# A change to a kernel

A Trainium2 kernel in Tile. Each change is traced through the code before it is run; then its result is given, and at the end why.

## The inputs

From the reference program:

~~~python
kernel_name = 'mk_gnn_preln_d1_gnn_r8_1a4c0d'
_drawn_inputs = setup_inputs
def setup_inputs(seed: int=0):
    np.random.seed(seed)
    _w = jnp.asarray
    def _rec_inputs():
        import jax
        import jax.numpy as jnp
        _gk = jax.random.key(seed)
        x = -0.0005121 + 1.001 * jax.random.normal(jax.random.fold_in(_gk, 1), (6250, 64), jnp.float32)
        _s = jax.random.randint(jax.random.fold_in(_gk, 2), (100000,), 0, 6250, jnp.int32)
        _d = jax.random.randint(jax.random.fold_in(_gk, 3), (100000,), 0, 6250, jnp.int32)
        _loop = jnp.arange(6250, dtype=jnp.int32)
        src = jnp.concatenate([_s, _d, _loop])
        dst = jnp.concatenate([_d, _s, _loop])
        _o = jnp.argsort(dst, stable=True)
        src = src[_o]
        dst = dst[_o]
        edge_attr_64 = -8.16379e-05 + 0.999858 * jax.random.normal(jax.random.fold_in(_gk, 12), (206250, 64), jnp.float32)
        return (x, src, dst, edge_attr_64)
    x, src, dst, edge_attr_64 = _rec_inputs()
    def _L0_gnn_setup():
        import jax, jax.numpy as jnp
        import numpy as np
        N_NODES = 6250
        N_EDGES = 200000
        HID = 64
        key = jax.random.key(seed)
        ks = jax.random.split(key, 8)
        node_feat = jax.random.normal(ks[0], (N_NODES, HID), dtype=jnp.float32)
        edge_feat = jax.random.normal(ks[1], (N_EDGES, HID), dtype=jnp.float32)
        src = jax.random.randint(ks[2], (N_EDGES,), 0, N_NODES, dtype=jnp.int32)
        dst = jax.random.randint(ks[3], (N_EDGES,), 0, N_NODES, dtype=jnp.int32)
        s1 = 1.0 / np.sqrt(HID)
        s2 = 1.0 / np.sqrt(2 * HID)
        W1 = jax.random.uniform(ks[4], (HID, 2 * HID), jnp.float32, -s1, s1)
        b1 = jax.random.uniform(ks[5], (2 * HID,), jnp.float32, -s1, s1)
        W2 = jax.random.uniform(ks[6], (2 * HID, HID), jnp.float32, -s2, s2)
        b2 = jax.random.uniform(ks[7], (HID,), jnp.float32, -s2, s2)
        return {'node_feat': node_feat, 'edge_feat': edge_feat, 'src': src, 'dst': dst, 'W1': W1, 'b1': b1, 'W2': W2, 'b2': b2}
    _L0_gnn_all = _L0_gnn_setup()
    _L0_gnn_in = {k: v for k, v in _L0_gnn_all.items() if k in ('W1', 'b1', 'W2', 'b2')}
    del _L0_gnn_all
    return {'x': x, 'src': src, 'dst': dst, 'edge_attr_64': edge_attr_64, 'L0_gnn_W1': _L0_gnn_in['W1'], 'L0_gnn_b1': _L0_gnn_in['b1'], 'L0_gnn_W2': _L0_gnn_in['W2'], 'L0_gnn_b2': _L0_gnn_in['b2']}
def setup_inputs(seed=0):
    import zlib
    import numpy as np
    out = dict(_drawn_inputs(seed))
    spreads = {}
    factors = {'L0_gnn_b1': 7.07, 'L0_gnn_b2': 3.761}
    for name, (base, spread) in spreads.items():
        noise = np.random.default_rng([zlib.crc32(name.encode()), seed]).standard_normal(out[name].shape)
        drawn = base * np.exp(spread * noise) if base else spread * noise
        out[name] = jnp.asarray(drawn.astype(out[name].dtype))
    for name, factor in factors.items():
        out[name] = (out[name] * factor).astype(out[name].dtype)
    return out
~~~

## The kernel

This version passes the check below. Parts that the changes do not touch are left out, as marked.

~~~python
from contextlib import ExitStack
import concourse.bass as bass
import concourse.tile as tile
from concourse import mybir
from concourse.bass import ds
from concourse.masks import make_identity
from concourse._compat import with_exitstack
F32 = mybir.dt.float32
BF16 = mybir.dt.bfloat16
I32 = mybir.dt.int32
F32R = mybir.dt.float32r
I16 = mybir.dt.int16
AF = mybir.ActivationFunctionType
OP = mybir.AluOpType
AX = mybir.AxisListType
PSUM = bass.MemoryType.PSUM
P = 128
N = 6250
E = 206250
D = 64
HID = 128
EPS = 1e-5
NP = 126
J = 8
G = -(-E // (P * J))
GN = 256
# ... lines 27 to 36 left out
QP = 32
assert WQ <= QP and JQ * QP == 128 and QS[-1] + WQ == CN
# ... lines 39 to 41 left out
GP = 18
PQ = 4
PK = J // PQ
GA = G - GP
# ... lines 46 to 51 left out
NX = 14
BT = 84
BN = V * BT
NH = BN // 2
NW = 23
NWIN = NW * BT - NX
NS = NWIN * V
IC = -(-NWIN // P)
NB = NW - (NS - N) // BN
SB = 8
ST_SECOND = SB * (BT // 6) + (BT - NX) // 6
# ... lines 63 to 67 left out
STEPS = BT // ST
assert STEPS % 2 == 0
# ... lines 70 to 72 left out
assert NC * CN == NS and NH % CN == 0 and CV * V == CN and NX * V % CN == 0 and ST_SECOND == SB * STEPS + (BT - NX) // ST
RC = P // JQ
NT = -(-NC // RC)
L1 = 256
NR = GN * P * J // L1 // P
QA = 96
assert QA > GA // 2
# ... lines 80 to 83 left out
WORDS_US = 2.9
LAND_US = 4.0
NEED_P = N - 31 * GP - 6
# ... lines 87 to 90 left out
def gnn_kernel(ctx: ExitStack, tc: tile.TileContext, x, src_t, dst_t, dst_g, edge, w1, b1, w2, b2, out):
    nc = tc.nc
    start = [b * BN - (NX * V if b > SB else 0) for b in range(NB)] + [N]
    pairs = [(start[b + 1] - start[b]) // 2 for b in range(NB)]
    assert max(pairs) == NP and 2 * sum(pairs) == N
    consts = ctx.enter_context(tc.tile_pool(name="consts", bufs=1))
    dram = ctx.enter_context(tc.tile_pool(name="dram", bufs=1, space=bass.MemoryType.DRAM))
    ps = ctx.enter_context(tc.tile_pool(name="ps", bufs=2, space=PSUM))
    work = ctx.enter_context(tc.tile_pool(name="work", bufs=2))
    small = ctx.enter_context(tc.tile_pool(name="small", bufs=1))
    table = dram.tile([HI * P, D], F32, name="table")
    packed = dram.tile([QA * 2 * P * J, 1], I32, name="packed")
    agg = ring = None
    keys = consts.tile([P, 2, NWIN + NX, 2], BF16, name="keys")
    h2 = consts.tile([P, HI, 2 * D], F32R, name="h2")
    late = ctx.enter_context(tc.tile_pool(name="late", bufs=1))
    pools = {n: tc.tile_pool(name=n, bufs=1, reuse_waits="tile", side=side) for n, side in
             (("early", "right"), ("sums", "right"), ("lists", "left"), ("ring", "left"))}
    early = pools["early"].__enter__()
# ... lines 110 to 114 left out
    def open_sums():
        nonlocal agg
        pools["early"].__exit__(None, None, None)
        agg = ctx.enter_context(pools["sums"]).tile([P, ACOLS], F32, name="sums")
    def clear_sums(k, n=4):
        a, z = k * ACOLS // n, (k + 1) * ACOLS // n
        nc.scalar.activation(agg[:, a:z], zero.to_broadcast([P, z - a]), AF.Copy)
# ... lines 122 to 124 left out
    nc.sync.dma_start(firsts_i.unsqueeze(2), dst_g.rearrange("q h (r k) -> q (h r) k", k=L1)[:, :, 0:1])
# ... lines 126 to 129 left out
    firstp_i = early.tile([1, GP * PQ], I32, name="firstp_i")
    nc.scalar.dma_start(firstp_i.rearrange("o (q r k) -> o q r k", r=2 * PQ, k=1),
                        dst_g.rearrange("q h (r k) -> q (h r) k", k=PK * P)[GA // 2:G // 2, :, 0:1].unsqueeze(0))
    xl = early.tile([P, HI + 1, D], F32, name="xl")
# ... lines 134 to 140 left out
    ones = consts.tile([P, P], F32, name="ones")
    nc.vector.memset(ones, 1.0)
    onesb = small.tile([P, P], BF16, name="onesb")
    nc.vector.memset(onesb, 1.0)
# ... lines 145 to 148 left out
    HW = V * P
    iota_hw = small.tile([P, IC + 1], F32, name="iota_hw")
    nc.gpsimd.iota(iota_hw, pattern=[[HW, IC + 1]], base=0, channel_multiplier=0,
                   allow_small_or_imprecise_dtypes=True)
    iota_v = pr.tile([P, P], F32, name="iota_v")
    nc.gpsimd.iota(iota_v, pattern=[[V, P]], base=-HW, channel_multiplier=0,
                   allow_small_or_imprecise_dtypes=True)
    nfirst = small.tile([P, IC], F32, name="nfirst")
    nc.gpsimd.iota(nfirst, pattern=[[HW, IC]], base=0, channel_multiplier=V,
# ... lines 158 to 163 stand in the diff
    nc.gpsimd.iota(iota, pattern=[[1, WR]], base=0, channel_multiplier=0,
                   allow_small_or_imprecise_dtypes=True)
    iota_lo = consts.tile([P, P], BF16, name="iota_lo")
    nc.gpsimd.iota(iota_lo, pattern=[[1, P]], base=0, channel_multiplier=0,
                   allow_small_or_imprecise_dtypes=True)
    iota_key = consts.tile([P, K + 1], BF16, name="iota_key")
    nc.gpsimd.memset(iota_key[:, K:], -1.0)
    nc.gpsimd.iota(iota_key[:, :K], pattern=[[1 << KEY_BITS, V], [1, HI]], base=0, channel_multiplier=0,
                   allow_small_or_imprecise_dtypes=True)
    edge_w = small.tile([P, 5], F32, name="edge_w")
    for k, of in enumerate((1.0 - WQ, 0.5, WQ - 0.5, SPAN - 0.5, float(WQ - W))):
        nc.gpsimd.memset(edge_w[:, k:k + 1], of)
    needed = small.tile([1, GP], F32, name="needed")
    nc.gpsimd.iota(needed, pattern=[[31, GP]], base=NEED_P, channel_multiplier=0,
# ... lines 178 to 182 left out
    row_n = early.tile([1, RC, JQ], F32, name="row_n")
# ... lines 184 to 188 left out
    iota_wr = consts.tile([P, W], F32, name="iota_wr")
    for q in range(PQ):
        nc.gpsimd.iota(iota_wr[q * QP:(q + 1) * QP, :], pattern=[[1, W]], base=0, channel_multiplier=-1,
                       allow_small_or_imprecise_dtypes=True)
    select = consts.tile([P, CN], F32, name="select")
    nc.gpsimd.memset(select, 1.0)
    for q in range(JQ):
        part = select[q * QP:(q + 1) * QP, :]
        nc.gpsimd.affine_select(part, part, pattern=[[1, CN]], compare_op=OP.is_equal, fill=0.0, base=-QS[q],
                                channel_multiplier=-1)
        nc.gpsimd.affine_select(part, part, pattern=[[0, CN]], compare_op=OP.is_ge, fill=0.0, base=WQ - 1,
                                channel_multiplier=-1)
    below = small.tile([P, P], BF16, name="below")
    nc.gpsimd.affine_select(below, onesb, pattern=[[1, P]], compare_op=OP.is_gt, fill=0.0,
# ... lines 203 to 208 left out
    nc.vector.tensor_tensor(from_hw, firsts.unsqueeze(2).to_broadcast([P, NR, IC + 1]),
                            iota_hw.unsqueeze(1).to_broadcast([P, NR, IC + 1]), op=OP.is_ge)
    n_hw = small.tile([P, NR], F32, name="n_hw")
    nc.vector.tensor_reduce(n_hw, from_hw, AX.X, OP.add)
    rest = small.tile([P, NR], F32, name="rest")
    nc.vector.scalar_tensor_tensor(rest, n_hw, -float(HW), firsts, op0=OP.mult, op1=OP.add)
    in_hw = pr.tile([P, NR, IC], BF16, name="in_hw")
    nc.vector.tensor_tensor(in_hw, from_hw[:, :, :IC], from_hw[:, :, 1:], op=OP.subtract)
    less = pr.tile([P, NR, P], BF16, tag="less", name="less")
    nc.vector.tensor_tensor(less, rest.unsqueeze(2).to_broadcast([P, NR, P]),
                            iota_v.unsqueeze(1).to_broadcast([P, NR, P]), op=OP.is_lt)
    pf = ps.tile([P, IC], F32, tag="po", name="pf", bufs=1)
# ... lines 221 to 223 left out
    row = small.tile([P, IC], F32, name="row")
    nc.vector.tensor_scalar(row, pf, float(P * NR - 1), 0.0, op0=OP.add, op1=OP.max)
# ... lines 226 to 228 left out
    nc.vector.tensor_scalar(middle, row, float(L1), float(L1 // 2), op0=OP.mult, op1=OP.add)
    nhalf = small.tile([P, IC], F32, name="nhalf")
    nc.vector.tensor_scalar(nhalf, nfirst, -1.0, 0.5, op0=OP.mult, op1=OP.add)
    def gather(rows, source, index, op=OP.bypass):
        nc.gpsimd.indirect_dma_start(out=rows, out_offset=None, in_=source,
# ... lines 234 to 237 left out
    def fetch_row(i):
        rows_of[i] = early.tile([P, L1], I32, name="rows", bufs=6)
        gather(rows_of[i], dst_g.rearrange("q h (r k) -> (q h r) k", k=L1), row_i[:, i:i + 1])
    def seek(i0, n):
        for i in range(i0, i0 + n):
            inrow = early.tile([P, L1], BF16, name="inrow", bufs=2)
            nc.scalar.activation(inrow, rows_of[i], AF.Sign, bias=nhalf[:, i:i + 1], accum_out=first[:, i, 1:2])
    def place(i0, n):
        to = first[:, i0:i0 + n, 0]
        nc.vector.scalar_tensor_tensor(to, first[:, i0:i0 + n, 1], -0.5, middle[:, i0:i0 + n],
                                       op0=OP.mult, op1=OP.add)
        nc.vector.tensor_scalar(first_i[:, i0:i0 + n], to, float(EA), None, op0=OP.min)
    rel = consts.tile([P, NT * RC, JQ, JP], BF16, name="rel")
    rel_p = consts.tile([P, GP, PQ, PK], F32, name="rel_p")
    off_p = consts.tile([P, GP], F32, name="off_p")
    base_i = consts.tile([1, G], I32, name="base_i")
    row2 = small.tile([P, G], F32, name="row2")
# ... lines 255 to 259 left out
    def chunk_starts(c0, c1, tag="po", bufs=1):
        px = ps.tile([P, GN], F32, tag=tag, name="pstart", bufs=bufs)
        for i in range(IC):
            a, z = max(-(-i * P // CV), c0), min(-(-(i + 1) * P // CV), c1)
            if a < z:
                nc.tensor.matmul(px[:1, a - c0:z - c0], first[:, i, 0:1], begins[:, a:z], start=True, stop=True)
        nc.scalar.activation(starts[:, c0:c1], px[:1, :c1 - c0], AF.Copy)
    def chunk_rows(c0, c1):
        s = starts[:, c0:c1]
        nc.vector.tensor_scalar(s, s, float(G * P * J - CE), None, op0=OP.min)
        nc.vector.tensor_copy(starts_i[:, c0:c1], s)
    def chunk_columns(t0, t1, tag="po", bufs=1):
        px = ps.tile([P, NT + 1], F32, tag=tag, name="pcols", bufs=bufs)
        n = (t1 - t0) * RC
        assert n <= JP * RC
        quarters = late.tile([P, JP * RC, JQ], F32, tag="dstq", bufs=2, name="quarters")[0:1, :n]
        nc.vector.tensor_tensor(quarters, starts[:, t0 * RC:t1 * RC].unsqueeze(2).to_broadcast([1, n, JQ]),
                                row_e.unsqueeze(1).to_broadcast([1, n, JQ]), op=OP.add)
        rows = [(t, quarters[:, (t - t0) * RC:(t - t0 + 1) * RC, :]) for t in range(t0, t1)]
        if t0 == 0:
            rows.append((NT, row_n))
        for t, of in rows:
            nc.tensor.matmul(px[:, t:t + 1], of.rearrange("o c q -> o (c q)"), ones[0:1, 0:1], start=True, stop=True)
        for a, z in ((t0, t1),) + (((NT, NT + 1),) if t0 == 0 else ()):
            nc.scalar.activation(cols[:, a:z], px[:, a:z], AF.Copy)
    def chunk_index(t0, t1):
        of = cols[:, t0:t1]
# ... lines 287 to 291 left out
        dsts[t] = late.tile([P, CQ], I32, tag="dstq", bufs=2, name="dstq")
        gather(dsts[t], dst_g.rearrange("q h (k o) -> (q h k) o", o=1), cols_i[:, t:t + 1])
    def chunk_nodes(t):
        dst = dsts.pop(t)
        relq = dst.bitcast(F32)
        nc.vector.tensor_scalar(relq, dst, cols[:, NT:], float(CN * RC * t), op0=OP.subtract, op1=OP.subtract)
        nc.vector.scalar_tensor_tensor(relq, iota_q, cols[:, t:t + 1], relq, op0=OP.subtract, op1=OP.max)
        known["n", t] = relq
    def chunk_turn(t):
        relq = known.pop(("n", t)).rearrange("r (p k) -> r k p", k=JP)
        pt = ps.tile([P, JP, P], F32, tag="po", name="pdst", bufs=1)
        for k in range(JP):
            nc.tensor.transpose(pt[:, k, :], relq[:, k, :], ident)
        nc.scalar.activation(rel[:, t * RC:(t + 1) * RC].rearrange("p c q k -> p (c q) k"),
                             pt.rearrange("p k r -> p r k"), AF.Copy)
    feats = {}
    bases = {}
    bank = ps.tile([P, GB * D], F32, name="bank", bufs=1)
# ... lines 310 to 314 left out
    assert sum(n for _, _, n in units) == NC
    unplaced = [sum(1 for unit in units if unit[0] == b) for b in range(NW)]
    def load(u):
# ... lines 318 to 320 left out
        at = nc.values_load_multi_w_load_instructions(
# ... lines 322 to 329 left out
    def chunk_hot(u):
# ... lines 331 to 351 left out
    def chunk_place(u):
        b, c, n = units[u]
        of = by_node.pop(u)
# ... lines 355 to 360 left out
    def add_sums():
        for g, placed in to_add:
            for b in range(GB):
                done_at[g + b] = max(made)
                half = slice(b * D, (b + 1) * D)
                to = agg[half, ds(bases.pop(g + b), W)]
                nc.vector.tensor_tensor(to, to, placed[half, :], op=OP.add)
        to_add.clear()
    def hot_groups(g):
        hot = work.tile([P, GB, J, WQ], F32, tag="hot", name="hotp")
        r = rel_p[:, g - GA:g - GA + GB].rearrange("p b q k -> p (b q k)")
        nc.vector.tensor_tensor(hot.rearrange("p b j w -> p (b j) w"),
                                r.unsqueeze(2).to_broadcast([P, GB * J, WQ]),
                                iota[:, :WQ].unsqueeze(1).to_broadcast([P, GB * J, WQ]), op=OP.is_equal)
        return hot
    def sum_groups(g, hot, tiles):
        for b in range(GB):
            for k in range(PK):
                for q in range(PQ):
                    j = q * PK + k
                    nc.tensor.matmul(bank[q * QP:q * QP + WQ, b * D:(b + 1) * D], hot[:, b, j, :],
                                     tiles[b][:, j, :], start=(k == 0), stop=(k == PK - 1))
        by_node["h", g] = work.tile([P, GB, D], F32, name="by_group", bufs=1)
        nc.scalar.activation(by_node["h", g].rearrange("p b d -> p (b d)"), bank, AF.Copy)
    def place_groups(g):
        of = by_node.pop(("h", g))
        placed = ps.tile([P, W], F32, tag="po", name="placed", bufs=1)
        sel = work.tile([P, GB, W], F32, name="sel", bufs=1)
        nc.vector.tensor_tensor(sel, iota_wr.unsqueeze(1).to_broadcast([P, GB, W]),
                                off_p[:, g - GA:g - GA + GB].unsqueeze(2).to_broadcast([P, GB, W]), op=OP.is_equal)
        for b in range(GB):
            nc.tensor.matmul(placed[b * D:(b + 1) * D, :], of[:, b, :], sel[:, b, :], start=True, stop=True)
        sum_p = work.tile([P, W], F32, name="sum_p", bufs=2)
        nc.scalar.activation(sum_p, placed, AF.Copy)
# ... lines 395 to 401 left out
    stat = late.tile([P, 4, HI], F32, name="stat")
# ... lines 403 to 405 left out
    def wide(a, h0, h1):
        return a[:, h0:h1].unsqueeze(2).to_broadcast([P, h1 - h0, D])
    def norm_mean():
        nc.vector.tensor_reduce(mean, xh, AX.X, OP.add)
        nc.vector.tensor_scalar(mean, mean, 1.0 / D, None, op0=OP.mult)
    def norm_center(k):
        h0, h1 = thirds[k]
        nc.vector.tensor_tensor(xh[:, h0:h1], xh[:, h0:h1], wide(mean, h0, h1), op=OP.subtract)
        part = pr.tile([P, h1 - h0, D], F32, name=f"square{k}")
        nc.scalar.activation(part, xh[:, h0:h1], AF.Square)
        squares[k] = part
    def norm_var(k):
        h0, h1 = thirds[k]
        nc.vector.tensor_reduce(var[:, h0:h1], squares.pop(k), AX.X, OP.add)
    def norm_root():
        nc.vector.tensor_scalar(var, var, 1.0 / D, EPS, op0=OP.mult, op1=OP.add)
        nc.scalar.activation(t, var, AF.Sqrt)
    def norm_scale():
        nc.vector.reciprocal(rs, t)
        nc.vector.tensor_tensor(t, rs, rs, op=OP.mult)
        nc.vector.tensor_tensor(t, t, var, op=OP.mult)
        nc.vector.tensor_scalar(t, t, -0.5, 1.5, op0=OP.mult, op1=OP.add)
        nc.vector.tensor_tensor(rs, rs, t, op=OP.mult)
    def norm_h(k):
        h0, h1 = thirds[k]
        nc.vector.scalar_tensor_tensor(xh[:, h0:h1], xh[:, h0:h1], 0.0, wide(rs, h0, h1), op0=OP.max, op1=OP.mult)
        nc.sync.dma_start(table.rearrange("(l h) d -> l h d", l=P)[:, h0:h1, :], xh[:, h0:h1])
        nc.scalar.activation(h2[:, h0:h1, :D], xh[:, h0:h1], AF.Copy)
    def norm_low(k):
        h0, h1 = thirds[k]
        nc.vector.tensor_tensor(h2[:, h0:h1, D:], xh[:, h0:h1], h2[:, h0:h1, :D], op=OP.subtract)
# ... lines 437 to 439 left out
    nc.scalar.activation(srcf, src, AF.Copy)
    srcv = srcf.rearrange("p (q h j) -> p q h j", h=2, j=J)
    for h in range(2):
        pt = ps.tile([P, J, P], F32, tag="pc", name="psrc")
        for j in range(J):
            nc.tensor.transpose(pt[:GA // 2, j, :], srcv[:, :, h, j], ident)
        nc.scalar.activation(srcl[:GA // 2, h].rearrange("q p j -> q j p"), pt[:GA // 2], AF.Copy)
    firstp = early.tile([1, GP, PQ], F32, name="firstp")
    nc.vector.tensor_copy(firstp.rearrange("o g q -> o (g q)"), firstp_i)
    pe = ps.tile([P, 2, GP], F32, tag="po", name="pe", bufs=1)
    nc.tensor.matmul(pe[:, 0, :], ones[0:1, :], firstp[:, :, 0], start=True, stop=True)
    for q in range(PQ):
        nc.tensor.matmul(pe[q * QP:(q + 1) * QP, 1, :], ones[0:1, :QP], firstp[:, :, q], start=True, stop=True)
    nc.scalar.activation(row2[:, GA:], pe[:, 0, :], AF.Copy)
    nc.vector.tensor_tensor(off_p, pe[:, 1, :], row2[:, GA:], op=OP.subtract)
# ... lines 455 to 461 left out
    seek(0, 6)
    norm_mean()
    place(0, 3)
    for i in range(6, 11):
        fetch_row(i)
    for k in range(3):
        norm_center(k)
        seek(6 + k, 1)
    place(3, 3)
    for k in range(3):
        norm_var(k)
    norm_root()
    nbase = small.tile([P, IC], F32, name="nbase")
    nc.vector.tensor_scalar(nbase, nfirst, float(1 << KEY_BITS), None, op0=OP.mult)
    w1s = consts.tile([P, HID], F32, name="w1s")
    nc.sync.dma_start(w1s[:D, :], w1)
    nc.sync.dma_start(w1s[D:, :], w1)
    w2s = consts.tile([HID, D], F32, name="w2s")
# ... lines 480 to 499 stand in the diff
    nc.sync.dma_start(dst_s, dst_g.rearrange("q h (r k) -> (q h r) k", k=PK * P)[GA * PQ:G * PQ, :])
    src_p = consts.tile([P, GP, PQ, PK], I32, name="src_p")
    def by_quarters():
        px = ps.tile([P, PQ, GP, PK], F32, tag="po", name="psrcq", bufs=1)
# ... lines 504 to 511 stand in the diff
        nc.vector.tensor_scalar(index, index, P - 1, None, op0=OP.bitwise_and)
        nc.vector.scalar_tensor_tensor(to, index, float(HI), tmp, op0=OP.mult, op1=OP.add)
    def find_groups():
        nc.vector.tensor_scalar(base_i[:, GA:], row2[0:1, GA:], 0.0, float(N - 1), op0=OP.max, op1=OP.min)
# ... lines 516 to 523 stand in the diff
        pt = ps.tile([P, PK, GP * PQ], F32, tag="po", name="pgrp", bufs=1)
        for k in range(PK):
            nc.tensor.transpose(pt[:, k, :], rel_s[:, k], ident[:GP * PQ, :GP * PQ])
        nc.scalar.activation(rel_p.rearrange("p g q k -> p (g q) k"), pt.rearrange("p k r -> p r k"), AF.Copy)
    behind = small.tile([P, IC], F32, name="behind")
    words_of = {}
    def fetch_words(i0, n, p, index):
        words_of[i0] = late.tile([P, 2, SLOTS + 1], I32, name="words", bufs=2)
        for i in range(n):
            gather(words_of[i0][:p, i, :], packed[:, :], index[i])
    def fetch_pair(i0):
        n = min(2, IC - i0)
        fetch_words(i0, n, P, [first_i[:, i:i + 1] for i in range(i0, i0 + n)])
    unpacked = {}
    def unpack(i0, n, p, base):
        words = words_of.pop(i0)
        klo = late.tile([P, 2, SLOTS], I32, name="klo")
        khi = late.tile([P, 2, SLOTS + 1], I32, name="khi")
        nc.vector.tensor_scalar(klo[:p, :n], words[:p, :n, :SLOTS], P - 1, None, op0=OP.bitwise_and)
        nc.vector.tensor_scalar(khi[:p, :n], words[:p, :n], LO_BITS, None, op0=OP.logical_shift_right)
        klof = late.tile([P, 2, SLOTS], BF16, name="klof")
        nc.scalar.activation(klof[:p, :n], klo[:p, :n], AF.Copy)
        khif = late.tile([P, 2, SLOTS + 1], BF16, name="khif")
        nc.vector.tensor_tensor(khif[:p, :n], khi[:p, :n], base.unsqueeze(2).to_broadcast([p, n, SLOTS + 1]),
                                op=OP.subtract)
        unpacked[i0] = klof, khif
    def turn(i0, n, p, cols):
        klof, khif = unpacked.pop(i0)
        pk = ps.tile([P, 2, 2, P], F32, tag="po", name="pk", bufs=1)
# ... lines 553 to 556 left out
        for a, z, col in cols:
            nc.scalar.activation(keys[:, :, col:col + z - a, :],
                                 pk[:, :, a:z].unsqueeze(3).to_broadcast([P, 2, z - a, 2]), AF.Copy)
        if i0 < IC:
            nc.scalar.activation(behind[:, i0:i0 + n], khif[:, :n, SLOTS], AF.Copy)
# ... lines 562 to 564 left out
    def turn_pair(i0):
        n = min(2, IC - i0)
        end = min(n * P, NWIN - i0 * P)
        mid = min(max((SB + 1) * BT - NX - i0 * P, 0), end)
        turn(i0, n, P, [(a, z, i0 * P + a + o) for a, z, o in ((0, mid, 0), (mid, end, NX)) if a < z])
    second_n = consts.tile([1, NX], I32, name="second_n")
    second_b = small.tile([NX, 1], F32, name="second_b")
    def second_flags():
        fl = small.tile([P, 3, IC], F32, name="fl")
        rank, tmp, one = (fl[:, k, :] for k in range(3))
        flag = small.tile([P, IC], BF16, name="flag")
        nc.vector.tensor_scalar(tmp, behind, 0.0, None, op0=OP.is_ge)
        nc.vector.scalar_tensor_tensor(flag, behind, float(SPAN), tmp, op0=OP.is_lt, op1=OP.mult)
        nc.vector.tensor_scalar(first[:, :, 2], first[:, :, 0], float(SLOTS), float(EA), op0=OP.add, op1=OP.min)
        nc.vector.tensor_scalar(first[:, :, 1], nbase, float(SPAN), None, op0=OP.add)
        nc.vector.tensor_scalar(one, nfirst, float(DUMP), None, op0=OP.subtract)
        prk = ps.tile([P, IC], F32, tag="po", name="prk", bufs=1)
        nc.tensor.matmul(prk, below, flag, start=True, stop=False)
        for i in range(IC - 1):
            nc.tensor.matmul(prk[:, i + 1:], onesb, flag[:, i:i + 1].to_broadcast([P, IC - 1 - i]),
                             start=False, stop=(i == IC - 2))
        nc.scalar.activation(rank, prk, AF.Copy)
        return lambda: second_ranks(flag, rank, one)
    def second_ranks(flag, rank, one):
        nc.vector.scalar_tensor_tensor(rank, rank, 1.0, flag, op0=OP.add, op1=OP.mult)
        pick = late.tile([P, IC, NX], F32, tag="dstq", bufs=2, name="pick")
        nc.vector.tensor_tensor(pick, rank.unsqueeze(2).to_broadcast([P, IC, NX]),
                                iota[:, 1:NX + 1].unsqueeze(1).to_broadcast([P, IC, NX]), op=OP.is_equal)
        pxn = ps.tile([P, 2 + NX], F32, tag="po", name="pxn", bufs=1)
        px, pn = pxn[:, :2], pxn[:, 2:]
        second = small.tile([NX, 2 + NX], F32, name="second")
        for i in range(IC):
            nc.tensor.matmul(px[:NX, :], pick[:, i, :], first[:, i, 1:3], start=(i == 0), stop=(i == IC - 1))
        for i in range(IC):
            nc.tensor.matmul(pn[:1, :], one[:, i:i + 1], pick[:, i, :], start=(i == 0), stop=(i == IC - 1))
        nc.scalar.activation(second[:, :2], px[:NX, :], AF.Copy)
        nc.scalar.activation(second[:1, 2:], pn[:1, :], AF.Copy)
        return lambda: second_words(second)
    def second_words(second):
        second_i = small.tile([NX, 1], I32, name="second_i")
        nc.vector.tensor_copy(second_i, second[:, 1:2])
        nc.vector.tensor_scalar(second_b, second[:, 0:1], float(SPAN), None, op0=OP.subtract)
        nc.vector.tensor_scalar(second_n, second[:1, 2:], float(DUMP), float(DUMP), op0=OP.add, op1=OP.min)
        queue.insert(0, (WORDS_US / 2, lambda: fetch_words(IC, 1, NX, [second_i[:, :]])))
    CHECKS = 3
# ... lines 610 to 612 left out
    def outside(n):
        which, k = divmod(n, 2)
        a = (rel_p.rearrange("p g q k -> p (g q k)"), off_p)[which]
        over = late.tile([P, CQ], F32, tag="dstq", bufs=2, name="over")[:, :a.shape[1]]
        nc.scalar.activation(over, a, AF.Relu, scale=1.0 if k else -1.0,
                             bias=edge_w[:, 4 * which:4 * which + 1] if k else 0.0, accum_out=bad[:, n:n + 1])
    def inside(n):
# ... lines 620 to 623 left out
        of = a[:, i * m:(i + 1) * m]
        over = late.tile([P, 2 * CQ], BF16, tag="dstq", bufs=2, name="over")[:, :of.shape[1]]
        at = bad[:, 4 + (which * CHECKS + i) * 2 + k:][:, :1]
        nc.scalar.activation(over, of, AF.Sign, scale=-1.0 if k else 1.0,
                             bias=edge_w[:, (1, 3 - which)[k]:(2, 4 - which)[k]], accum_out=at)
    def limits():
        nc.vector.tensor_reduce(sums_bad[:, :2], bad[:, :4].rearrange("p (n k) -> p n k", k=2), AX.X, OP.add)
        nc.vector.tensor_reduce(sums_bad[:, 2:], bad[:, 4:4 + 4 * CHECKS].rearrange("p (n k) -> p n k", n=2),
                                AX.X, OP.add)
        nc.vector.tensor_tensor(needed, row2[0:1, GA:], needed, op=OP.is_lt)
        nc.vector.tensor_reduce(found[:, 4:5], needed, AX.X, OP.max)
        pb = ps.tile([P, 4], F32, tag="po", name="pb", bufs=1)
        nc.tensor.matmul(pb, ones, sums_bad, start=True, stop=True)
        nc.scalar.activation(found[:, :4], pb[:1, :], AF.Copy)
    odd_i = small.tile([1, 1], I32, name="odd_i")
    def limits_found():
        nc.vector.tensor_scalar(found[:, 0:2], found[:, 0:2], 0.0, None, op0=OP.is_gt)
        nc.vector.tensor_scalar(found[:, 2:4], found[:, 2:4], 2.0 * EA, None, op0=OP.not_equal)
        nc.vector.tensor_reduce(found[:, 5:6], found[:, :5], AX.X, OP.add)
# ... lines 643 to 648 left out
    def count(b, s):
# ... lines 650 to 652 left out
        if r == 0:
            n = min(ST * (1 if n == 0 else R - 1 if n < R else R), NW * BT - t)
            hots[:] = [work.tile([P, R * ST, P], BF16, name="hot_lo"),
                       work.tile([P, R * ST, K + 1], BF16, name="hot_key")]
            for k, (hot, iota_k) in enumerate(zip(hots, (iota_lo, iota_key))):
                m = hot.shape[2] // 2
                nc.vector.tensor_tensor(
                    hot[:, :n].rearrange("p t (m o) -> p t m o", o=2),
                    iota_k.rearrange("p (m o) -> p m o", o=2).unsqueeze(1).to_broadcast([P, n, m, 2]),
                    keys[:, k, t:t + n, :].unsqueeze(2).to_broadcast([P, n, m, 2]), op=OP.is_equal)
# ... lines 663 to 665 left out
        pc = ps.tile([P, 2, 512], F32, tag="pc", name="pc")
        for j in range(ST):
            k, m = divmod(j, ST // 2)
            nc.tensor.matmul(pc[:, k, m * K:(m + 1) * K], hot_lo[:, j, :], hot_key[:, j, :K],
                             start=True, stop=True)
        half, i = divmod(s, STEPS // 2)
        nc.scalar.activation(
            ring[:, (2 * b + half) % 3, :, i * ST * V:(i + 1) * ST * V].rearrange("p h (k m) -> p h k m", k=2),
            pc[:, :, :ST // 2 * K].rearrange("p k (m h) -> p h k m", h=HI), AF.Copy)
    def open_pv(b):
        pvs[b] = [ps.tile([P, 512], F32, tag="pv", name="pv")[:, :BN], 0]
    def multiply(b, upto):
# ... lines 678 to 680 left out
        assert upto < HI or unplaced[b] == 0
        a, z = sorted(((2 * b) % 3, (2 * b + 1) % 3))
        of = ring[:, a:z + 1:z - a]
        for h in range(done, upto):
            nc.tensor.matmul(pv.rearrange("p (k n) -> p k n", k=2), h2[:, h, :], of[:, :, h, :],
                             start=(h == 0), stop=(h == HI - 1))
        pvs[b][1] = max(done, upto)
    tail = work.tile([P, NX * V], F32, name="tail", bufs=1)
    def add_products(b):
        pv, done = pvs.pop(b)[:2]
        assert done == HI
        n = BN - (NX * V if b == SB else 0)
        for a, z in ((0, n),) if 2 * b % 3 != 2 else ((0, NH), (NH, n)):
            to = agg[:, start[b] + a:start[b] + z]
            k = column(b, start[b] + a)
            nc.vector.tensor_tensor(to, to, pv[:, k:k + z - a], op=OP.add)
        if b == SB:
            k = column(b, start[b] + n)
            nc.vector.tensor_copy(tail, pv[:, k:k + NX * V])
    def add_seconds(k):
        n = min(4, NX - k)
        node = nc.values_load_multi_w_load_instructions(
            second_n[0:1, k:k + n], engines=[mybir.EngineType.DVE], min_val=0, max_val=DUMP,
            skip_runtime_bounds_check_because="sums of a node's number and 0, at most DUMP by a min")[1]
        for j in range(n):
# ... lines 706 to 718 stand in the diff
        nc.tensor.matmul(ph[:, :n], w1s, agg[:, start[b]:start[b + 1]], start=True, stop=True)
        outs[b] = late.tile([HID, BN], F32, tag="khi", name="hid")
        nc.scalar.activation(outs[b][:, :n], ph[:, :n], AF.Relu, bias=b1s)
# ... lines 722 to 729 stand in the diff
        outs[b] = y
    def mlp_add(b):
        y = outs[b]
        nc.vector.tensor_tensor(y[:pairs[b]], y[:pairs[b]], xs.pop(b)[:pairs[b]], op=OP.add)
    def mlp_store(b):
        y = outs.pop(b)
        nc.sync.dma_start(out[start[b]:start[b + 1], :].rearrange("(p k) d -> p k d", k=2), y[:pairs[b]])
    parts_of = {}
# ... lines 738 to 746 stand in the diff
        if g >= G:
            return
        if g not in parts_of:
            load_h(g)
        for j in range(J):
            queue.append((GATHER_US, lambda j=j: gather(
                parts_of[g][:, j, :], table[:, :], src_p[:, g - GA, j // PK, j % PK:j % PK + 1], OP.add)))
        queue.append((0.0, lambda: fetched.setdefault(g, pool[0])))
    fetched = {}
    def pool_until(us):
        while queue and pool[0] <= us:
            cost, f = queue.pop(0)
            pool[0] += cost
            f()
    def features_h(g):
        read_bases(g, GB)
        sum_groups(g, hot_groups(g), [parts_of.pop(g + b) for b in range(GB)])
        for b in range(GB):
            fetch_h(g + 2 * GB + b)
    fetch_pair(0)
# ... lines 767 to 770 left out
    place(6, 3)
    chunk_starts(0, 2 * RC, "pc", 2)
    src_hi = late.tile([P, GP * J], I32, tag="dstq", bufs=2, name="src_hi")
# ... lines 774 to 778 left out
    chunk_columns(0, 2, "pc", 2)
    turn_pair(0)
    seek(9, 3)
    norm_scale()
    chunk_index(0, 2)
    fetch_dst(0)
    fetch_pair(2)
    by_quarters()
    for k in range(3):
        norm_h(k)
    load(1)
    open_ring()
    todo = {}
# ... lines 792 to 812 stand in the diff
        101: [lambda: then(0, second_flags)],
        103: [lambda: then(1, todo[0])],
        106: [lambda: todo[1]()],
        117: [lambda: unpack(IC, 1, NX, second_b)],
        119: [lambda: turn(IC, 1, NX, [(0, NX, (SB + 1) * BT - NX)])],
        113: [lambda: outside(0)],
# ... lines 819 to 825 stand in the diff
    assert ST_SECOND // R * R > 119
    for k in range(4 * CHECKS):
        before.setdefault((9 + k // 2) * STEPS + 1 + k % 2 * 3, []).append(lambda k=k: inside(k))
    for k in range(1, (IC + 1) // 2):
        n = (17, 30, 44, 58, 72, 86, 97)[k - 1]
        if k > 2:
            before.setdefault(n - AHEAD, []).append(
                lambda k=k: queue.insert(0, (WORDS_US, lambda: fetch_pair(2 * k))))
        before.setdefault(n, []).append(lambda k=k: unpack_pair(2 * k))
        before.setdefault(n + 1, []).append(lambda k=k: turn_pair(2 * k))
    for t in range(1, NT):
        n = (0, 18, 72, 76, 88)[t]
        before.setdefault(n, []).append(lambda t=t: queue.insert(0, (GATHER_US, lambda: fetch_dst(t))))
        n += 14
        before.setdefault(n, []).append(lambda t=t: chunk_nodes(t))
        before.setdefault(n + 1, []).append(lambda t=t: chunk_turn(t))
    def clock(n):
        return n * HEAD_US if n < STEPS else STEPS * HEAD_US + (n - STEPS) * STEP_US
    steps = [(b, s) for b in range(NW) for s in range(STEPS)]
    first_step = [steps.index((b, 0)) for b in range(NW)]
# ... lines 846 to 866 stand in the diff
        upto = h_next
        def f():
            add_sums()
            for m in range(NW, NB):
                if (start[m + 1] + 30) * (E / N) <= upto * P * J and m not in queued:
                    queued.add(m)
                    ready.append(m)
        at(n, f)
    for n, (b, s) in enumerate(steps):
        for f in before.get(n, []):
            f()
        count(b, s)
        if b >= 1 and s < len(PRODUCTS):
            multiply(b - 1, PRODUCTS[s])
        if b >= 1 and s == PLACES:
            for u in places[b - 1]:
                chunk_place(u)
        if b >= 1 and s == ADDED:
# ... lines 885 to 904 stand in the diff
    pool_until(2 * last * STEP_US)
    for n in sorted(later):
        for f in later[n]:
# ... lines 908 to 913 stand in the diff
        if k == 0:
            for u in places[NW - 1]:
                chunk_place(u)
        m, odd_part = divmod(k, 2)
        if m < len(rest):
            if odd_part:
                mlp_product(rest[m])
                mlp_add(rest[m])
                mlp_store(rest[m])
            else:
                mlp_hidden(rest[m])
    multiply(NW - 1, HI)
    add_products(NW - 1)
    mlp_hidden(NW - 1)
    while h_next < G:
        features_h(h_next)
        place_groups(h_next)
        add_sums()
        h_next += GB
    mlp_product(NW - 1)
    mlp_add(NW - 1)
    mlp_store(NW - 1)
# ... lines 936 to 942 stand in the diff
    order.__exit__(None, None, None)
    odd = nc.values_load(odd_i, min_val=0, max_val=5)
    with tc.If(odd > 0):
        nc.vector.memset(agg, 0.0)
        dst2 = keys.rearrange("p k t o -> p (k t o)").bitcast(I32)[:, :2 * P * J].rearrange("p (h k) -> p h k", h=2)
        nc.sync.dma_start(dst2, dst_g)
        top = small.tile([P, 2], F32, name="top")
        for which in (OP.min, OP.max):
            nc.vector.tensor_reduce(top, dst2, AX.X, which)
            diag2 = work.tile([P, P, 2], F32, tag="feat", bufs=4, name="diag2")
            nc.vector.tensor_tensor(diag2, ident.unsqueeze(2).to_broadcast([P, P, 2]),
                                    top.unsqueeze(1).to_broadcast([P, P, 2]), op=OP.mult)
            pe2 = ps.tile([P, GN], F32, tag="po", name="pe2", bufs=1)
            nc.tensor.matmul(pe2, ones, diag2.rearrange("p q h -> p (q h)"), start=True, stop=True)
            if which == OP.min:
                nc.vector.tensor_copy(row2, pe2[:, :G])
                nc.vector.tensor_scalar(base_i, row2[0:1, :], 0.0, float(N - 1), op0=OP.max, op1=OP.min)
        wide, wide_i = (keys.rearrange("p k t o -> p (k t o)").bitcast(I32)[0:1, 2 * P * J + k * G:][:, :G]
                        for k in range(2))
        wide = wide.bitcast(F32)
        nc.vector.tensor_tensor(wide, pe2[0:1, :G], row2[0:1, :], op=OP.subtract)
        nc.vector.tensor_scalar(wide_i, wide, float(WR), None, op0=OP.add)
        nc.vector.tensor_scalar(wide_i, wide_i, WR_BITS, None, op0=OP.arith_shift_right)
        with tc.For_i(0, G, 1) as g:
            feat = work.tile([P, J, D], F32, tag="pfeat", bufs=4, name="feat2")
            hsrc = work.tile([P, J, D], F32, tag="pfeat", bufs=4, name="hsrc2")
            nc.sync.dma_start(feat.rearrange("p j d -> p (j d)"),
                              edge.rearrange("(g p j) d -> g p (j d)", p=P, j=J)[ds(g, 1), :, :]
# ... lines 971 to 978 left out
            nc.vector.tensor_tensor(left, dst_1, row2[:, ds(g, 1)].to_broadcast([P, J]), op=OP.subtract)
# ... lines 980 to 984 left out
            with tc.For_i(0, more, 1) as w:
                hot = work.tile([P, J, WR], F32, tag="pfeat", bufs=4, name="hotr")
                nc.vector.tensor_tensor(hot, left.unsqueeze(2).to_broadcast([P, J, WR]),
                                        iota.unsqueeze(1).to_broadcast([P, J, WR]), op=OP.is_equal)
                nc.vector.tensor_scalar(left, left, float(WR), None, op0=OP.subtract)
                pr2 = ps.tile([D, WR], F32, tag="po", name="pr2", bufs=1)
                for j in range(J):
                    nc.tensor.matmul(pr2, feat[:, j, :], hot[:, j, :], start=(j == 0), stop=False)
# ... lines 993 to 1000 stand in the diff
    import concourse.bacc as bacc
    from concourse.bass_utils import run_bass_kernel_spmd
    src, dst, edge = (np.asarray(a) for a in (src, dst, edge_attr_64))
    src_t = np.full(G * P * J, N, src.dtype)
    src_t[:E] = src
    dst_g = np.full(GN * P * J, dst[-1], dst.dtype)
    dst_g[:E] = dst
    edge_p = np.zeros((G * P * J, D), edge.dtype)
    edge_p[:E] = edge
    def by_tiles(a):
        return np.ascontiguousarray(a[:G * P * J].reshape(G, P, J).transpose(1, 0, 2).reshape(P, G * J))
    arrays = {
# ... lines 1013 to 1016 left out
        "edge": edge_p,
# ... lines 1018 to 1020 left out
        "b2": np.ascontiguousarray(L0_gnn_b2),
# ... lines 1022 to 1025 left out
    args.append(nc.dram_tensor("out_y", (N, D), F32, kind="ExternalOutput").ap())
# ... lines 1027 to 1030 left out
~~~

## The check

Each version is built for the chip and then run in the instruction-level simulator with its race detector on. The run must end, and the outputs must be finite and agree with the reference within bounds. A version can fail by a data race, a semaphore race, a deadlock, NaN or inf, wrong values, a read of memory that it has not written, or a refusal by the build. The simulator fills memory that was never written with NaN and refuses most reads of bytes that still belong to an earlier tile. Tile gives a tile its slot at its first write; tiles of one tag take their slots in the order in which the code first writes them, while other ready work may be reordered; a deadlock over slots is found when the kernel is built. The race detector takes semaphore waits and drains, with what follows from them, as order. Queue order serves between TensorE's matmuls and transposes, except in the row-tile case below; on another engine it does not order a compute instruction's write after an earlier compute instruction's read, whatever the distance. It also counts as data races, when nothing orders them, two engines on one PSUM bank and 32-partition quadrant, reads included; two matmuls from different row tiles of one tiling mode into one bank and quadrant; and two Pool instructions in which different Q7 cores both read or both write the same 16 partitions, the cores being counted from each operand's start partition. A wait on an engine's compute instruction covers its earlier compute instructions. Most reads of SBUF or PSUM bytes last written under another tensor's name are refused, padding included.

## Change 1, to the kernel above

~~~diff
--- before.py
+++ after.py
@@ -158,6 +158,11 @@
                    allow_small_or_imprecise_dtypes=True)
     ident = consts.tile([P, P], F32, name="ident")
     make_identity(nc, ident)
+    spread = early.tile([P, PQ, QP, PQ], F32, name="spread")
+    nc.gpsimd.memset(spread, 0.0)
+    for q in range(PQ):
+        for b in range(PQ):
+            nc.gpsimd.tensor_copy(spread[q * QP:(q + 1) * QP, b, :, b], ident[q * QP:(q + 1) * QP, q * QP:(q + 1) * QP])
     identb = small.tile([P, P], BF16, name="identb")
     nc.gpsimd.tensor_copy(identb, ident)
     iota = consts.tile([P, WR], F32, name="iota")
@@ -480,20 +485,8 @@
     nc.sync.dma_start(w2s, w2)
     b1s = consts.tile([HID, 1], F32, name="b1s")
     nc.sync.dma_start(b1s, b1.rearrange("(p o) -> p o", o=1))
-    b2s = consts.tile([3, D], BF16, name="b2s")
-    b2f = small.tile([3, 2, D], F32, name="b2f")
-    nc.sync.dma_start(b2f[:, 0], b2.unsqueeze(0).to_broadcast([3, D]))
-    def bias_parts():
-        part = small.tile([3, D], BF16, name="b2_part")
-        rows = b2f[:, 1]
-        for k in range(3):
-            nc.vector.tensor_copy(part, b2f[:, 0])
-            nc.vector.tensor_tensor(b2f[:, 0], b2f[:, 0], part, op=OP.subtract)
-            if k == 0:
-                nc.vector.tensor_scalar(rows, part, ident[:3, 0:1], None, op0=OP.mult)
-            else:
-                nc.vector.scalar_tensor_tensor(rows, part, ident[:3, k:k + 1], rows, op0=OP.mult, op1=OP.add)
-        nc.vector.tensor_copy(b2s, rows)
+    b2s = consts.tile([NP, D], F32, name="b2s")
+    nc.sync.dma_start(b2s, b2.unsqueeze(0).to_broadcast([NP, D]))
     src_s = early.tile([P, GP, PQ, PK], I32, name="src_s")
     nc.sync.dma_start(src_s.rearrange("p g b k -> p (g b k)"), src_t[:, GA * J:])
     dst_s = early.tile([GP * PQ, PK * P], I32, name="dst_s")
@@ -504,8 +497,9 @@
         rows = src_s.bitcast(F32)
         for q in range(PQ):
             for b in range(PQ):
-                nc.tensor.matmul(px[b * QP:(b + 1) * QP, q], ident[:, q * QP:(q + 1) * QP], rows[:, :, b, :],
-                                 start=True, stop=True)
+                own = slice(q * QP, (q + 1) * QP)
+                nc.tensor.matmul(px[:, q], spread[own, b].rearrange("p a c -> p (a c)"), rows[own, :, b, :],
+                                 start=(b == 0), stop=(b == PQ - 1))
         nc.scalar.activation(src_p.rearrange("p g q k -> p q g k"), px, AF.Copy)
     def table_rows(to, index, tmp):
         nc.vector.tensor_scalar(tmp, index, LO_BITS, None, op0=OP.logical_shift_right)
@@ -516,8 +510,8 @@
         first_q = small.tile([GP * PQ, 1], F32, name="first_q")
         nc.vector.tensor_copy(first_q, dst_s[:, 0:1])
         rel_s = early.tile([GP * PQ, PK * P], F32, name="rel_s")
-        nc.vector.tensor_scalar(rel_s.rearrange("r (k b a) -> r k b a", k=PK, b=PQ),
-                                dst_s.rearrange("r (a b k) -> r k b a", b=PQ, k=PK), first_q, None, op0=OP.subtract)
+        nc.vector.tensor_scalar(rel_s.rearrange("r (k p) -> r k p", k=PK),
+                                dst_s.rearrange("r (p k) -> r k p", k=PK), first_q, None, op0=OP.subtract)
         known["g"] = rel_s.rearrange("r (k p) -> r k p", k=PK)
     def turn_groups():
         rel_s = known.pop("g")
@@ -706,13 +700,20 @@
             to = agg[:, ds(node[j], V)]
             nc.vector.tensor_tensor(to, to, tail[:, (k + j) * V:(k + j + 1) * V], op=OP.add)
     xs = {}
-    turns = [0]
+    turns = [0, 0]
     def residual(b):
-        xs[b] = late.tile([NP, 2, D], F32, tag=("words", "dstq")[turns[0] % 2], name="xs", bufs=2)
-        nc.sync.dma_start(xs[b][:pairs[b]], x[start[b]:start[b + 1], :].rearrange("(p k) d -> p k d", k=2))
+        if b not in xs:
+            xs[b] = late.tile([NP, 2, D], F32, tag=("words", "dstq")[turns[1] % 2], name="xs", bufs=2)
+            turns[1] += 1
+            nc.sync.dma_start(xs[b][:pairs[b]], x[start[b]:start[b + 1], :].rearrange("(p k) d -> p k d", k=2))
+    biased = set()
+    def bias(b):
+        if b not in biased:
+            biased.add(b)
+            of = xs[b][:pairs[b]]
+            nc.gpsimd.tensor_tensor(of, of, b2s[:pairs[b]].unsqueeze(1).to_broadcast([pairs[b], 2, D]), op=OP.add)
     outs = {}
     def mlp_hidden(b):
-        residual(b)
         n = start[b + 1] - start[b]
         made[b >= NW] = start[b + 1]
         ph = ps.tile([P, BN], F32, tag="po", name="ph", bufs=1)
@@ -722,8 +723,7 @@
     def mlp_product(b):
         po = ps.tile([P, 2, D], F32, tag="po", name="po", bufs=1)
         for k in range(2):
-            nc.tensor.matmul(po[:pairs[b], k, :], onesb[:3, :pairs[b]], b2s, start=True, stop=False)
-            nc.tensor.matmul(po[:pairs[b], k, :], outs[b][:, k:2 * pairs[b]:2], w2s, start=False, stop=True)
+            nc.tensor.matmul(po[:pairs[b], k, :], outs[b][:, k:2 * pairs[b]:2], w2s, start=True, stop=True)
         y = late.tile([NP, 2, D], F32, tag=("klo", "khif")[turns[0] % 2], name="y")
         turns[0] += 1
         nc.scalar.activation(y[:pairs[b]], po[:pairs[b]], AF.Copy)
@@ -738,9 +738,8 @@
     def load_h(g):
         if g < G:
             parts_of[g] = work.tile([P, J, D], F32, name="pfeat", bufs=4)
-            rows = edge[g * P * J:(g + 1) * P * J, :].rearrange("(q a b k) d -> b a q (k d)", a=QP, b=PQ, k=PK)
-            for b in range(PQ):
-                nc.sync.dma_start(parts_of[g][b * QP:(b + 1) * QP].rearrange("p (q k) d -> p q (k d)", k=PK), rows[b])
+            nc.sync.dma_start(parts_of[g].rearrange("p (q k) d -> p q (k d)", k=PK),
+                              edge[g * P * J:(g + 1) * P * J, :].rearrange("(q p k) d -> p q (k d)", p=P, k=PK))
     queue = []
     pool = [0.0]
     def fetch_h(g):
@@ -792,21 +791,21 @@
     def then(k, f):
         todo[k] = f()
     before = {
-        1: [lambda: seek(12, IC - 12), lambda: chunk_nodes(0)],
+        1: [lambda: seek(12, IC - 12)],
         2: [lambda: [fetch_h(g) for g in range(GA, GA + 4)],
-            lambda: queue.insert(4, (WORDS_US, lambda: fetch_pair(4))), lambda: chunk_turn(0)],
-        3: [lambda: place(9, 3)],
+            lambda: queue.insert(4, (WORDS_US, lambda: fetch_pair(4))), lambda: chunk_nodes(0)],
+        3: [lambda: place(9, 3), lambda: chunk_turn(0)],
         5: [lambda: place(12, IC - 12)],
         6: [find_groups],
-        7: [lambda: norm_low(0)],
         8: [turn_groups],
-        9: [lambda: norm_low(1)],
-        11: [lambda: norm_low(2)],
-        13: [open_sums],
-        15: [lambda: clear_sums(0)],
-        17: [lambda: clear_sums(1)],
-        19: [lambda: clear_sums(2)],
-        21: [lambda: clear_sums(3)],
+        11: [lambda: norm_low(0)],
+        13: [lambda: norm_low(1)],
+        15: [lambda: norm_low(2)],
+        16: [open_sums],
+        17: [lambda: clear_sums(0)],
+        20: [lambda: clear_sums(1)],
+        29: [lambda: clear_sums(2)],
+        32: [lambda: clear_sums(3)],
         64: [lambda: chunk_starts(2 * RC, NC)],
         68: [lambda: chunk_rows(2 * RC, NC), lambda: chunk_columns(2, NT)],
         71: [lambda: chunk_index(2, NT)],
@@ -819,7 +818,6 @@
         114: [lambda: outside(1)],
         115: [lambda: outside(2)],
         116: [lambda: outside(3)],
-        104: [bias_parts],
         212: [limits],
         216: [limits_found],
     }
@@ -846,21 +844,22 @@
     last = len(steps)
     SUMS, PLACES, LAYERS = (7, 10, 13), 3, (8, 11)
     PRODUCTS = (5, 12, 19, 26, 33, 41, HI)
-    ADDED = 10
+    ADDED, LOADED = 10, 2
+    GROUPS, PLACED = (0, 1, 2, 4), (1, 2, 4, 5)
     ready = []
     queued = set()
     later = {}
     def at(step, f, *a):
         later.setdefault(step, []).append(lambda: f(*a))
     def mlp(m, n):
-        for k, f in ((0, mlp_hidden), (2, mlp_product), (8, mlp_add), (9, mlp_store)):
+        for k, f in ((0, mlp_hidden), (2, mlp_product), (6, mlp_add), (7, mlp_store)):
             at(n + k, f, m)
     places = {}
     for u, (b, c, _) in enumerate(units):
         i = u - min(v for v in range(u + 1) if units[v][0] == b)
         n = 5 + 3 * i if b == 0 else first_step[b] + SUMS[i]
         places.setdefault(b, []).append(u)
-        at(n - 2 if b else n, chunk_hot, u)
+        at(n - 1, chunk_hot, u)
         at(n, chunk_sum, u)
     h_next = GA
     def add_later(n):
@@ -885,20 +884,26 @@
             add_products(b - 1)
             if b - 1 > SB:
                 ready.append(b - 1)
-        if b - 2 == SB and s < -(-NX // 4):
-            add_seconds(s * 4)
-            if s == -(-NX // 4) - 1:
+        k = n - (first_step[SB + 1] + ADDED + 1)
+        if 0 <= k < -(-NX // 4):
+            add_seconds(k * 4)
+            if k == -(-NX // 4) - 1:
                 ready[:0] = range(SB + 1)
-        if s in LAYERS and ready:
+        if s == LOADED:
+            for m in ready[:len(LAYERS)]:
+                residual(m)
+                at(n + LAYERS[0] - LOADED - 1, bias, m)
+        if s in LAYERS and ready and ready[0] in xs:
             mlp(ready.pop(0), n)
         for f in later.pop(n, []):
             f()
         if n >= 3:
-            if h_next < G and fetched.get(h_next + 1, 1e9) + LAND_US <= clock(n):
+            if h_next < G and s in GROUPS and fetched.get(h_next + 1, 1e9) + LAND_US <= clock(n):
                 features_h(h_next)
-                at(n + 2, place_groups, h_next)
+                n_placed = next((k for k in range(n + 2, last) if steps[k][1] in PLACED), last)
+                at(n_placed, place_groups, h_next)
                 h_next += GB
-                add_later(next((k for k in range(n + 4, last) if steps[k][1] == 6), last))
+                add_later(next((k for k in range(n_placed + 1, last) if steps[k][1] == 6), last))
             if n == 3:
                 pool[0] = clock(n - 1) + OPENING_US
             pool_until(clock(n) + LAND_US)
@@ -908,6 +913,10 @@
             f()
     add_sums()
     rest = ready
+    assert len(rest) <= 3
+    for m in rest + [NW - 1]:
+        residual(m)
+        bias(m)
     parts = 2 * len(rest) + 2
     for k in range(parts):
         multiply(NW - 1, min(HI * (k + 1) // parts, HI - 1))
@@ -936,7 +945,7 @@
     add_sums()
     for m in range(NW, NB):
         if m not in queued:
-            for f in (mlp_hidden, mlp_product, mlp_add, mlp_store):
+            for f in (residual, bias, mlp_hidden, mlp_product, mlp_add, mlp_store):
                 f(m)
     for g in range(GA, G):
         assert done_at[g] <= 31 * (g - GA) + NEED_P, (g, done_at[g], 31 * (g - GA) + NEED_P)
@@ -993,8 +1002,9 @@
                     nc.tensor.matmul(pr2, hsrc[:, j, :], hot[:, j, :], start=False, stop=(j == J - 1))
                 at = nc.s_assert_within(first_n + w * WR, 0, N + W - 1)
                 nc.vector.tensor_tensor(agg[:D, ds(at, WR)], agg[:D, ds(at, WR)], pr2, op=OP.add)
+        biased.clear()
         for b in range(NB):
-            for f in (mlp_hidden, mlp_product, mlp_add, mlp_store):
+            for f in (residual, bias, mlp_hidden, mlp_product, mlp_add, mlp_store):
                 f(b)
 def kernel(x, src, dst, edge_attr_64, L0_gnn_W1, L0_gnn_b1, L0_gnn_W2, L0_gnn_b2):
     import numpy as np
~~~

### Trace

1. The diff, hunk by hunk.
- New tile `spread` [128,4,32,4] F32 in `early`: a GpSimd memset and 16 GpSimd copies from `ident`.
- `b2s` becomes [126,64] F32, loaded by a broadcast DMA; `bias_parts` goes.
- `by_quarters`: four accumulating matmuls per q into `px[:, q]` (tag "po"), operands on partitions `own`.
- `find_groups`: `rel_s` loses the (b a) permutation.
- `residual` is guarded and gets its own counter for tags "words"/"dstq"; new `bias` adds `b2s` into `xs[b]` on GpSimd; `mlp_hidden` no longer calls `residual`.
- `mlp_product`: the bias matmul goes; one matmul per k.
- `load_h`: one DMA in layout "(q p k)".
- `before`: steps move; `open_sums` 13 to 16, `clear_sums` to 17, 20, 29, 32.
- Schedule: `LOADED`, `GROUPS`, `PLACED`, shorter `mlp` offsets, `chunk_hot` at n-1, `add_seconds` earlier.
- Tail, leftover blocks and the `If` branch call `residual` and `bias`.

2. Constants. G = ceil(206250/1024) = 202, GA = 184, PQ = 4, PK = 2, QP = 32. `HEAD_US`, `STEP_US`, V and ST are left out. Eight steps below `LAYERS = (8, 11)`, `SUMS` up to 13 and `ST_SECOND = SB * (BT // 6) + ...` equal to `SB * STEPS + (BT - NX) // ST` fit ST = 6, STEPS = 14: 8·14 + 11 = 123, and `ST_SECOND // R * R > 119` agrees.

3. `spread` content. For partition q·32+a', `spread[., b, a, c]` is 1 when a = a' and c = b. Flattened "(a c)", the column is m = 4a + c. The memset writes every byte first, so no NaN is read. Size is 4·32·4·4 = 2048 bytes per partition; the pool total cannot be formed from the printed lines.

4. Do the Pool copies race? Both operands start at partition q·32 with 32 channels. With cores counted from each operand's start partition, the copy for q = 1 has core 0 on partitions 32-47, while the memset had core 2 there. Memset against copy is a write-after-write on the same bytes, which Tile tracks with a semaphore. Copies of one q use the same cores. Copies of different q touch different partitions. The reads of `ident[32:64]` by cores 0-1 meet `nc.gpsimd.tensor_copy(identb, ident)`, which reads partitions 32-47 with core 2. Both are reads, so there is no data dependency, and the check counts such a pair. Whether Tile adds a wait here is not visible; `make_identity` is also not printed. This stays a possible race.

5. `by_quarters` values. `rows[p, g, b, k]` holds edge p·8 + 2b + k of group g. For q and b, lhsT is [32,128] on partitions q·32.., rhs is [32,18,2]. Output partition 4a + b receives `rows[q*32 + a, g, b, k]`, edge (32q + a)·8 + 2b + k = 256q + 2(4a + b) + k. With p = 4a + b this is 256q + 2p + k, which matches "(q p k)" in `load_h` and "r (p k)" in `rel_s`. For q = 3, a = 31, b = 3, k = 1: 768 + 254 + 1 = 1023, the last edge. The other three b add zero products. The layouts agree.

6. `by_quarters` banks. `px` is [128,4,18,2] F32: 144 values, 576 bytes per partition, so one tile in one 2 KiB bank. `px[:, q]` covers bytes 144q to 144q + 143 on all 128 partitions, hence all four quadrants. The groups run one after another: q = 0 (b = 0 with start, then 1, 2, 3), then q = 1. The start of q = 1 clears the written-bits of the bank only after q = 0 has finished accumulating, and data stays, so the sums are right in program order.

7. Which row tile does each matmul use? The Trainium skill, "TensorE: Matmul & The Clock Gate", says the row position follows the start partition of lhsT and rhs. `spread[own, b]` and `rows[own, :, b, :]` start at 0, 32, 64 and 96 for q = 0..3, all with K = 32 and M = 128: four row tiles of one tiling mode. Before the change, `ident[:, q*QP:(q+1)*QP]` and `rows[:, :, b, :]` started at partition 0 with K = 128, one row tile, and only the column tiles differed. Now matmul (q=0, b=3) from row tile 0 and matmul (q=1, b=0) from row tile 32 write the same bank and the same quadrants, in different columns. What orders them? They are neighbours on TensorE. They write disjoint bytes, and no other engine's instruction stands between them; the only reader, `nc.scalar.activation(src_p..., px, AF.Copy)`, comes after all 16. Two TensorE instructions get queue order only, and the check does not accept queue order across row tiles. The Trainium skill, "PSUM — Partial Sum Buffer", states that different row tiles cannot use one bank at the same time, that software must synchronise them, and that this was measured to raise the collision error at four or more columns; here there are 36. The waits on `spread` come from Pool and say nothing of the earlier matmul's completion. The same pair recurs at q = 1 to 2 and q = 2 to 3. This is a bank conflict on every schedule.

8. Operand legality there. A start at partition 96 with 32 rows is one of the allowed positions 0/32/64/96. "p a c -> p (a c)" on `spread[own, b]` is contiguous, 128 columns. GpSimd touches SBUF only. No refusal follows from these lines.

9. `bias`. `of = xs[b][:pairs[b]]` and `b2s[:pairs[b]]` both start at partition 0, in SBUF, written by DMA before the read. `b2s` has all 126 rows loaded and `max(pairs) == NP`. The result is y + (x + b2), the same sum in F32. In the `If` branch `xs.pop(b)` has emptied `xs` and `biased.clear()` resets the set, so each block is loaded and biased once. In `mlp_product` each k has `start=True` and nothing accumulates; `po` is 512 bytes in one bank.

10. Slots of `xs`. At s = 2 up to two blocks load, one per tag; `mlp` starts at s = 8 and 11, and `mlp_add` follows 6 steps later, at s = 0 and s = 3 of the next block. At that block's s = 2, the tag of the second tile holds one live tile plus one new: two of `bufs=2`. In the tail at most four tiles alternate over two tags of two slots, which fits exactly when nothing else is live. "dstq" is also used by `inside` up to step 14·14 + 4 = 200 with short-lived `over` tiles; `xs` first loads once `ready` fills, from `first_step[9] + 11 + 3` = 140. At s = 1 one slot is held, so `over` has the other; at s = 4 the old tile was freed at s = 3. Lines 620-623 are left out. No slot cycle is shown.

11. `clear_sums` timing. `add_products(0)` at n = 14 + 10 = 24 touches `agg[:, start[0]:start[1]]`, the first of about 23 blocks, inside quarter 0, cleared at 17. `add_sums` touches high node columns, so it must be traced after step 32. Groups start only at s in (0,1,2,4), and the add lands at the next s = 6: step 20 if the first group starts at 14-16, step 34 from a start at 18 (placed at 29) or later. The start depends on `clock` constants that are left out. An early add would read uncleared `agg`, but it would come after `by_quarters` in the run.

12. Weighing. The row-tile conflict of step 7 is certain and lies in the opening, ahead of the main loop. The Pool read pair of step 4 is possible, earlier still, and of the same class. The uncleared read of step 11 is possible and later. A build refusal for space or slots would precede all of them, but the printed lines show none. The forecast is a data race on the bank of `px`.

Verdict before the run: it fails with a data race (chance of passing: 7 in 100).

### Result

The version failed with a data race.

~~~text
PsumBankConflict: PSUM bank conflict (core 0): PE WRITE(psrcq_477) and the earlier PE WRITE(psrcq_477) both use PSUM bank 0, partitions 0-31, and nothing orders them: the earlier instruction is PE instruction #75 and engine PE is only synchronized with PE instructions through #71. PSUM collision: two Tensor Engine matmuls from different row tiles (stationary operands at SBUF partitions 0 and 32, tiling mode 32x128) write the same PSUM bank quadrant (partitions 0-127 and 0-127) without ordering. The PE array runs different row tiles of one tiling mode concurrently; on trn2 this is NRT error 1004 (PSUM_COLLISION) at 4 or more fp32 columns per matmul and silently wrong sums at 1-2 columns.
Prior Instruction I-481 :  PE Matmult out=[dt.float32@psrcq_477_set:[[144, 128], [1, 36]]] in=[dt.float32@src_s_364_set+6:[[144, 32], [8, 18], [1, 2]], dt.float32@spread_119_set+384:[[512, 32], [1, 128]]] start_tensor_calc=False stop_tensor_calc=True tile_size=(32, 128) tile_position=(0, 0) 
Current Instruction I-482 :  PE Matmult out=[dt.float32@psrcq_477_set+36:[[144, 128], [1, 36]]] in=[dt.float32@src_s_364_set+4608:[[144, 32], [8, 18], [1, 2]], dt.float32@spread_119_set+16384:[[512, 32], [1, 128]]] start_tensor_calc=True stop_tensor_calc=False tile_size=(32, 128) tile_position=(32, 0) 
~~~

## Trying a fix

Step 7 found it: I-481 (tile_position (0, 0), the last b of q = 0) and I-482 ((32, 0), the first of q = 1) write psrcq_477 in bank 0, PE being known only through #71. Every matmul needs one row tile; windows of a diagonal with step PQ supply this, since 4p + 3 = m + 128q - b + 3 gives m = 4a + b.

~~~diff
--- before.py
+++ after.py
@@ -159,9 +159,8 @@
     ident = consts.tile([P, P], F32, name="ident")
     make_identity(nc, ident)
-    spread = early.tile([P, PQ, QP, PQ], F32, name="spread")
-    nc.gpsimd.memset(spread, 0.0)
-    for q in range(PQ):
-        for b in range(PQ):
-            nc.gpsimd.tensor_copy(spread[q * QP:(q + 1) * QP, b, :, b], ident[q * QP:(q + 1) * QP, q * QP:(q + 1) * QP])
+    spread = early.tile([P, PQ * P + PQ - 1], F32, name="spread")
+    nc.gpsimd.memset(spread, 1.0)
+    nc.gpsimd.affine_select(spread, spread, pattern=[[1, PQ * P + PQ - 1]], compare_op=OP.is_equal, fill=0.0,
+                            base=1 - PQ, channel_multiplier=-PQ)
     identb = small.tile([P, P], BF16, name="identb")
     nc.gpsimd.tensor_copy(identb, ident)
@@ -498,6 +497,6 @@
         for q in range(PQ):
             for b in range(PQ):
-                own = slice(q * QP, (q + 1) * QP)
-                nc.tensor.matmul(px[:, q], spread[own, b].rearrange("p a c -> p (a c)"), rows[own, :, b, :],
+                first_col = q * P + PQ - 1 - b
+                nc.tensor.matmul(px[:, q], spread[:, first_col:first_col + P], rows[:, :, b, :],
                                  start=(b == 0), stop=(b == PQ - 1))
         nc.scalar.activation(src_p.rearrange("p g q k -> p q g k"), px, AF.Copy)
~~~

All sixteen matmuls contract partitions 0-127, so one row tile remains and queue order serves. Rows outside quarter q have no 1 in their window, and the sums keep the layout of step 5. The two full-width Pool instructions also remove step 4's reads from shifted start partitions. The new width is 515 columns, 12 bytes more per partition than before, a small space risk in `early`. Later races that the first fault hid are the larger doubt. Chance of passing: 77 in 100.

The patched version passed the check.

The run confirms that the patch builds, fits in `early` and leaves no conflict; it was not run on a chip. It cures the fault: all sixteen matmuls share one row tile, and `px` keeps its layout. It gives up the 32-row operands, so each matmul contracts 128 rows, and the Pool copies. "Every matmul needs one row tile" is too strong: a bank for each row tile, or a wait, would also do.

## Why change 1 failed

The rule that decides the case is in the message and in the Trainium skill, "PSUM — Partial Sum Buffer": different row tiles of one tiling mode must not write one bank and quadrant unsynchronised. These matmuls are wide enough for the collision error, so a chip would be harmed too (not run).

The original kernel had the same one-bank tile. There every matmul took 128 rows from partition 0, a single row tile, for which queue order serves.

The trace in hindsight. Step 7 decided it and holds.

Step 11's "about 23 blocks" is loose: it fits the `NW = 23` blocks that `add_products` handles, while `start` names `NB` blocks. `NP = 126` gives BN = 252 and V = 3, so NS = 5754 and NB = 23 + 2 = 25. The verdict did not use it.

Step 2 inferred ST = 6 from asserts. Steps 4, 10 and 11 rested on left-out lines or on unseen waits.

The patched version keeps the `xs` tags of step 10 and the `clear_sums` steps of step 11. The check met no slot cycle, uncleared read or space refusal there. It no longer has the Pool copies of step 4.

To carry over. When a change slices matmul operands to 32-partition ranges with different start partitions, work out the PSUM bank and quadrants that each row tile writes. Disjoint columns in one bank do not separate them; row tiles of one tiling mode that would write the same bank and quadrant need separate banks or quadrants, or a wait or an explicit drain between them, or the operands can be reshaped so that these matmuls share one row tile.
